# Layer 0: re-timing of the side work (side-bank producers, consumers and the gate's down projection) within the attention steps

A Trainium2 kernel in raw Bass, reviewed for correctness before it was run.

## The reference

~~~python
import numpy as np
import jax
import jax.numpy as jnp
def _softmax(x, axis=-1):
    return jax.nn.softmax(x, axis=axis)
def _gelu(x):
    return jax.nn.gelu(x, approximate=True)
def _silu(x):
    return jax.nn.silu(x)
def _sigmoid(x):
    return jax.nn.sigmoid(x)
def _layernorm(x, axis=-1, eps=1e-05):
    m = jnp.mean(x, axis=axis, keepdims=True)
    v = jnp.var(x, axis=axis, keepdims=True)
    return (x - m) / jnp.sqrt(v + eps)
def _scatter_add(tgt, idx, src, axis=0):
    return tgt.at[idx].add(src)
def _segment_sum(src, seg, n):
    return jax.ops.segment_sum(src, seg, n)
kernel_name = 'mk_recurrent_d2_jaxref_r8_67088a'
def setup_inputs(seed: int=0):
    np.random.seed(seed)
    _w = jnp.asarray
    def _L0_attn_setup():
        import jax, jax.numpy as jnp
        import numpy as np
        B, T, C, H = (2, 256, 128, 16)
        HD = C // H
        key = jax.random.key(seed)
        ks = jax.random.split(key, 10)
        s = 0.02
        x = jax.random.normal(ks[0], (B, T, C), dtype=jnp.float32)
        Wq = jax.random.normal(ks[1], (C, C), dtype=jnp.float32) * s
        bq = jnp.zeros((C,), dtype=jnp.float32)
        Wk = jax.random.normal(ks[2], (C, C), dtype=jnp.float32) * s
        bk = jnp.zeros((C,), dtype=jnp.float32)
        Wv = jax.random.normal(ks[3], (C, C), dtype=jnp.float32) * s
        bv = jnp.zeros((C,), dtype=jnp.float32)
        Wp = jax.random.normal(ks[4], (C, C), dtype=jnp.float32) * s
        bp = jnp.zeros((C,), dtype=jnp.float32)
        resolve_level = jnp.float32(0.7)
        return {'x': x, 'Wq': Wq, 'bq': bq, 'Wk': Wk, 'bk': bk, 'Wv': Wv, 'bv': bv, 'Wp': Wp, 'bp': bp, 'resolve_level': resolve_level}
    _L0_attn_in = _L0_attn_setup()
    def _L0_ffn_setup():
        import jax, jax.numpy as jnp
        import numpy as np
        DIM = 128
        HIDDEN = 384
        SCALE = 1.0 / 127.0
        def _dequant(w_int, dtype):
            return w_int.astype(dtype) * jnp.asarray(SCALE, dtype)
        key = jax.random.key(seed)
        k_x, k_g, k_u, k_d = jax.random.split(key, 4)
        x = jax.random.normal(k_x, (4, 256, DIM), dtype=jnp.float32)
        w_gate = jax.random.randint(k_g, (HIDDEN, DIM), -127, 128, dtype=jnp.int32)
        w_up = jax.random.randint(k_u, (HIDDEN, DIM), -127, 128, dtype=jnp.int32)
        w_down = jax.random.randint(k_d, (DIM, HIDDEN), -127, 128, dtype=jnp.int32)
        return {'x': x, 'w_gate': w_gate, 'w_up': w_up, 'w_down': w_down}
    _L0_ffn_in = _L0_ffn_setup()
    def _L1_attn_setup():
        import jax, jax.numpy as jnp
        import numpy as np
        TRUNC_LEN = 1024
        def _get_k(ab, h_0, l):
            D = h_0.shape[0]
            num_a = ab.shape[0] - D
            N = ab.shape[1]
            L = TRUNC_LEN
            ab_p = jnp.pad(ab, ((0, 0), (1, L - N - 1 + L % 2)))
            ab_p = ab_p.at[:num_a, 0].set(1.0)
            AB = jnp.fft.rfft(ab_p, axis=-1)
            A = AB[:num_a]
            Bn = AB[num_a:]
            R = D // num_a
            A_rep = jnp.repeat(A, R, axis=0)
            K = Bn / A_rep + h_0[:, None].astype(Bn.dtype)
            k = jnp.fft.irfft(K, n=L + L % 2, axis=-1)[:, :l]
            return k
        key = jax.random.key(seed)
        k1, k2, k3 = jax.random.split(key, 3)
        B, L, D, N = (4, TRUNC_LEN, 128, 64)
        u = jax.random.normal(k1, (B, L, D), dtype=jnp.float32)
        ab = jax.random.normal(k2, (2 * D, N), dtype=jnp.float32) * 0.01
        h_0 = jax.random.normal(k3, (D,), dtype=jnp.float32)
        return {'u': u, 'ab': ab, 'h_0': h_0}
    _L1_attn_in = _L1_attn_setup()
    def _L1_ffn_setup():
        import jax, jax.numpy as jnp
        import numpy as np
        TOP_K = 2
        key = jax.random.key(seed)
        ks = jax.random.split(key, 6)
        B, T, H, E, F = (2, 256, 128, 8, 512)
        s = 0.02
        return {'hidden_states': jax.random.normal(ks[0], (B, T, H), dtype=jnp.float32), 'router_w': jax.random.normal(ks[1], (E, H), dtype=jnp.float32) * s, 'w1': jax.random.normal(ks[2], (E, F, H), dtype=jnp.float32) * s, 'b1': jax.random.normal(ks[3], (E, F), dtype=jnp.float32) * s, 'w2': jax.random.normal(ks[4], (E, H, F), dtype=jnp.float32) * s, 'b2': jax.random.normal(ks[5], (E, H), dtype=jnp.float32) * s}
    _L1_ffn_in = _L1_ffn_setup()
    _d = {'L0_attn_x': _L0_attn_in['x'], 'L0_attn_Wq': _L0_attn_in['Wq'], 'L0_attn_bq': _L0_attn_in['bq'], 'L0_attn_Wk': _L0_attn_in['Wk'], 'L0_attn_bk': _L0_attn_in['bk'], 'L0_attn_Wv': _L0_attn_in['Wv'], 'L0_attn_bv': _L0_attn_in['bv'], 'L0_attn_Wp': _L0_attn_in['Wp'], 'L0_attn_bp': _L0_attn_in['bp'], 'L0_attn_resolve_level': _L0_attn_in['resolve_level'], 'L0_ffn_w_gate': _L0_ffn_in['w_gate'], 'L0_ffn_w_up': _L0_ffn_in['w_up'], 'L0_ffn_w_down': _L0_ffn_in['w_down'], 'L1_attn_ab': _L1_attn_in['ab'], 'L1_attn_h_0': _L1_attn_in['h_0'], 'L1_ffn_router_w': _L1_ffn_in['router_w'], 'L1_ffn_w1': _L1_ffn_in['w1'], 'L1_ffn_b1': _L1_ffn_in['b1'], 'L1_ffn_w2': _L1_ffn_in['w2'], 'L1_ffn_b2': _L1_ffn_in['b2']}
    _x0 = _d['L0_attn_x']
    _d['L0_attn_x'] = jax.random.normal(jax.random.fold_in(jax.random.key(seed), 1), (16, 512, 128), dtype=_x0.dtype)
    del _x0
    return _d
def reference(L0_attn_x, L0_attn_Wq, L0_attn_bq, L0_attn_Wk, L0_attn_bk, L0_attn_Wv, L0_attn_bv, L0_attn_Wp, L0_attn_bp, L0_attn_resolve_level, L0_ffn_w_gate, L0_ffn_w_up, L0_ffn_w_down, L1_attn_ab, L1_attn_h_0, L1_ffn_router_w, L1_ffn_w1, L1_ffn_b1, L1_ffn_w2, L1_ffn_b2):
    def _L0_attn_ref(x, Wq, bq, Wk, bk, Wv, bv, Wp, bp, resolve_level):
        import jax, jax.numpy as jnp
        import numpy as np
        B, T, C, H = (2, 256, 128, 16)
        HD = C // H
        Bx, Tx, Cx = x.shape
        def heads(W, b):
            y = jnp.einsum('btc,dc->btd', x, W) + b
            return y.reshape(Bx, Tx, H, HD).transpose(0, 2, 1, 3)
        q = heads(Wq, bq)
        k = heads(Wk, bk)
        v = heads(Wv, bv)
        scale = 1.0 / jnp.sqrt(jnp.float32(HD))
        attn = jnp.einsum('bhqd,bhkd->bhqk', q, k) * scale
        attn = attn * (0.5 + 0.5 * resolve_level)
        attn = jax.nn.softmax(attn, axis=-1)
        y = jnp.einsum('bhqk,bhkd->bhqd', attn, v)
        y = y.transpose(0, 2, 1, 3).reshape(Bx, Tx, Cx)
        return jnp.einsum('btc,dc->btd', y, Wp) + bp
    def _L0_ffn_ref(x, w_gate, w_up, w_down):
        import jax, jax.numpy as jnp
        import numpy as np
        DIM = 128
        HIDDEN = 384
        SCALE = 1.0 / 127.0
        def _dequant(w_int, dtype):
            return w_int.astype(dtype) * jnp.asarray(SCALE, dtype)
        wg = _dequant(w_gate, x.dtype)
        wu = _dequant(w_up, x.dtype)
        wd = _dequant(w_down, x.dtype)
        gate = jnp.einsum('bsd,hd->bsh', x, wg)
        up = jnp.einsum('bsd,hd->bsh', x, wu)
        h = jax.nn.silu(gate) * up
        return jnp.einsum('bsh,dh->bsd', h, wd)
    def _L1_attn_ref(u, ab, h_0):
        import jax, jax.numpy as jnp
        import numpy as np
        TRUNC_LEN = 1024
        def _get_k(ab, h_0, l):
            D = h_0.shape[0]
            num_a = ab.shape[0] - D
            N = ab.shape[1]
            L = TRUNC_LEN
            ab_p = jnp.pad(ab, ((0, 0), (1, L - N - 1 + L % 2)))
            ab_p = ab_p.at[:num_a, 0].set(1.0)
            AB = jnp.fft.rfft(ab_p, axis=-1)
            A = AB[:num_a]
            Bn = AB[num_a:]
            R = D // num_a
            A_rep = jnp.repeat(A, R, axis=0)
            K = Bn / A_rep + h_0[:, None].astype(Bn.dtype)
            k = jnp.fft.irfft(K, n=L + L % 2, axis=-1)[:, :l]
            return k
        B, l, D = u.shape
        k = _get_k(ab, h_0, l)
        n = 2 * l - l % 2
        Kf = jnp.fft.rfft(k.T, n=n, axis=0)
        Uf = jnp.fft.rfft(u, n=n, axis=1)
        Y = Kf[None, :, :] * Uf
        y = jnp.fft.irfft(Y, n=n, axis=1)[:, :l]
        return y.astype(u.dtype)
    def _L1_ffn_ref(hidden_states, router_w, w1, b1, w2, b2):
        import jax, jax.numpy as jnp
        import numpy as np
        TOP_K = 2
        x = hidden_states
        router_logits = jnp.einsum('bth,eh->bte', x, router_w)
        topk_values, topk_indices = jax.lax.top_k(router_logits, TOP_K)
        topk_weights = jax.nn.softmax(topk_values.astype(jnp.float32), axis=-1).astype(x.dtype)
        h1 = jnp.einsum('bth,efh->btef', x, w1) + b1
        h1 = jax.nn.gelu(h1, approximate=False)
        expert_outputs = jnp.einsum('btef,ehf->bteh', h1, w2) + b2
        gather_idx = topk_indices[..., None]
        topk_expert_outputs = jnp.take_along_axis(expert_outputs, gather_idx, axis=2)
        mixed_output = jnp.sum(topk_expert_outputs * topk_weights[..., None], axis=2)
        return mixed_output
    x = L0_attn_x
    xn = _layernorm(x, axis=-1)
    s = _L0_attn_ref(xn, L0_attn_Wq, L0_attn_bq, L0_attn_Wk, L0_attn_bk, L0_attn_Wv, L0_attn_bv, L0_attn_Wp, L0_attn_bp, L0_attn_resolve_level)
    g = _silu(_L0_ffn_ref(xn, L0_ffn_w_gate, L0_ffn_w_up, L0_ffn_w_down))
    x = x + s * g
    xn = _layernorm(x, axis=-1)
    s = _L1_attn_ref(xn, L1_attn_ab, L1_attn_h_0)
    g = _silu(_L1_ffn_ref(xn, L1_ffn_router_w, L1_ffn_w1, L1_ffn_b1, L1_ffn_w2, L1_ffn_b2))
    x = x + s * g
    return x
_drawn_inputs = setup_inputs
def setup_inputs(seed=0):
    import zlib
    import numpy as np
    out = dict(_drawn_inputs(seed))
    spreads = {'L0_attn_bq': (0.0, 0.8),
     'L0_attn_bk': (0.0, 2.0),
     'L0_attn_bv': (0.0, 0.1),
     'L0_attn_bp': (0.0, 0.1)}
    factors = {'L0_attn_Wq': 8.0,
     'L0_attn_Wk': 8.0,
     'L1_attn_ab': 8.0,
     'L1_attn_h_0': 8.0,
     'L1_ffn_router_w': 8.0,
     'L1_ffn_w1': 8.0,
     'L1_ffn_b1': 8.0,
     'L1_ffn_w2': 8.0,
     'L1_ffn_b2': 21.505}
    for name, (base, spread) in spreads.items():
        noise = np.random.default_rng([zlib.crc32(name.encode()), seed]).standard_normal(out[name].shape)
        drawn = base * np.exp(spread * noise) if base else spread * noise
        out[name] = jnp.asarray(drawn.astype(out[name].dtype))
    for name, factor in factors.items():
        out[name] = (out[name] * factor).astype(out[name].dtype)
    return out
~~~

## The kernel before

This version passed the check below.

Parts that the change does not touch are left out, as marked.

~~~python
import numpy as np
import concourse.bass as bass
from concourse import mybir
from contextlib import ExitStack
FP32 = mybir.dt.float32
FP32R = mybir.dt.float32r
INT32 = mybir.dt.int32
ALU = mybir.AluOpType
ACT = mybir.ActivationFunctionType
AX = mybir.AxisListType
B, T, C = 16, 512, 128
TT = T // 128
EPS = 1e-5
H, HD = 16, 8
HG = 4
NG = H // HG
GR = HG * HD
VW = 32
VG = HG * VW + 2
FFN = 384
FC = FFN // 128
STEPS = NG * TT
HALF = STEPS // 2
AHEAD = 12
FILL = 384
WAKE = 14
class Resident:
    def __init__(self, nc, ctx):
        self.x = ctx.enter_context(nc.sbuf_tensor("x_all", [128, B * TT, C], FP32))
        self.xn = ctx.enter_context(nc.sbuf_tensor("xn_all", [128, B * TT, C], FP32))
        self.ident = ctx.enter_context(nc.sbuf_tensor("ident", [128, 128], FP32))
# ... lines 32 to 39 left out
def layer0(nc, res, dram, load_early):
    with ExitStack() as ctx:
        def sb(name, shape, dt=FP32):
            return ctx.enter_context(nc.sbuf_tensor(name, shape, dt))
        def sem(name):
            return ctx.enter_context(nc.semaphore(name))
# ... lines 46 to 48 left out
        bp_row = sb("bp_row", [128, C])
        wg, wu, wd = sb("wg", [C, FFN]), sb("wu", [C, FFN]), sb("wd", [128, FC, C])
        minus_half = sb("minus_half", [128, TT])
        stats = [sb(f"stats{k}", [128, TT, 6]) for k in range(2)]
# ... lines 53 to 56 left out
        xn = sb("xn", [128, TT, C])
        xnT = sb("xnT", [C, T])
        q_full, k_full = (sb(n, [128, T]) for n in ("q_full", "k_full"))
        q_hi, q_lo, k_hi, k_lo = (sb(n, [128, T], FP32R) for n in ("q_hi", "q_lo", "k_hi", "k_lo"))
# ... lines 61 to 71 left out
        silu_g, up = ([sb(f"{n}{p}", [128, T]) for p in range(2)] for n in ("silu_g", "up"))
        hT = sb("hT", [128, FC, T])
        tanh_z = sb("tanh_z", [128, TT, C])
        gate = [sb(f"gate{p}", [128, TT, C]) for p in range(2)]
        s_out = sb("s_out", [128, TT, C])
        def ps(name, shape):
            return ctx.enter_context(nc.psum_tensor(name, shape, FP32))
# ... lines 79 to 87 left out
        xn_ready = [sem("xn_ready"), sem("xn_out_ready")]
        side_ready, side_free = sem("side_ready"), sem("side_free")
        hi_ready, lo_ready, tanh_ready, h_ready = sem("hi_ready"), sem("lo_ready"), sem("tanh_ready"), sem("h_ready")
        parts_stored = sem("parts_stored")
        qk_loaded = [sem(f"qk_loaded{p}") for p in range(2)]
# ... lines 93 to 96 left out
        y_evacuated, y_moved, den_inverted, yT_ready = sem("y_evacuated"), sem("y_moved"), sem("den_inverted"), sem("yT_ready")
        den_stored, den_gathered, inverse_stored, inverse_spread = (
            sem(n) for n in ("den_stored", "den_gathered", "inverse_stored", "inverse_spread"))
        biased, gated, x1_ready = sem("biased"), sem("gated"), sem("x1_ready")
        def wait(eng, s, v):
            if not isinstance(v, int) or v > 0:
                eng.wait_ge(s, v)
        def h_before(b, f):
            return FC * b + {0: 0, 1: 2 - FC, 2: 1}[f]
        def exps(b, s, i):
            return HG * (STEPS * b + s) + i + 1
        def max_pairs(b, s, u):
            return 2 * (STEPS * b + s + AHEAD) + u + 1
        def qk_landed(b, p):
            return 2 * 16 * ((b - p) // 2 + 1) if isinstance(b, int) else 2 * 8 * (b - p) + 2 * 16
        SIDE = ["v", "g0", "u0", "g1", "u1", "max1", "g2", "u2", "xnT", "proj", "q", "k", "max0", None, None, "down"]
        OF = {"xnT": 2, "q": 2, "k": 2, "proj": -1, "max1": 0}
        HEAD_SIDE = ["bias", "xnT", "q", "k", "v", "g0", "u0", "g1", "u1", "g2", "u2", "down", "max0", "xnT", "q", "k"]
        HEAD_FIRST = 4
        def of(what):
            return OF.get(what, 1)
        def has_side(b, s):
            what = SIDE[s]
            if what is None:
                return False
            return not isinstance(b, int) or 0 <= b + of(what) < B
        def side(b, s):
            if isinstance(b, int):
                return len(HEAD_SIDE) + sum(has_side(a, t) for a in range(b) for t in range(STEPS)) + sum(has_side(b, t) for t in range(s))
            full = sum(w is not None for w in SIDE)
            return side(1, 0) - full + full * b + sum(w is not None for w in SIDE[:s])
        def side_of(b, what):
            return side(b, SIDE.index(what))
        def k_made(b):
            if isinstance(b, int) and b < 2:
                return (HEAD_SIDE.index("k") if b == 0 else len(HEAD_SIDE) - 1) + 1
            return side_of(b - 2, "k") + 1
        def max_group(s):
            return s + AHEAD >= STEPS, (s + AHEAD) % STEPS // TT, s % TT
        def max_pair(u):
            return 2 - 2 * u
        def has_max(b, s):
            return not (isinstance(b, int) and b == B - 1 and max_group(s)[0])
        def bodies(one):
            one(0, 0)
# ... lines 142 to 146 left out
        def tiles(b):
            return slice(TT * b, TT * b + TT) if isinstance(b, int) else bass.ds(TT * b, TT)
        def tile(b, t):
            return slice(TT * b + t, TT * b + t + 1) if isinstance(b, int) else bass.ds(TT * b + t, 1)
        def is_first(b):
            return isinstance(b, int) and b == 0
        def exists(b):
            return not isinstance(b, int) or b < B
        LOADS = 16 * (7 + 1 + 3 + 2)
        block = ctx.enter_context(nc.Block())
        @block.sync
        def _(sp):
            x_src = dram["x"].rearrange("b (t p) c -> p (b t) c", p=128)
            sp.dma_start(res.x[:, 0:2 * TT, :], x_src[:, 0:2 * TT, :]).then_inc(x_loaded, 16)
            for dst, src in ((wq, "wqT"), (wk, "wkT"), (wv, "wvT"), (wp, "wpT"), (wg_int, "wgT"), (wu_int, "wuT"),
                             (res.ident, "ident")):
                sp.dma_start(dst[:, :], dram[src]).then_inc(loaded, 16)
            sp.dma_start(wd_int.rearrange("p (f c) -> p f c", f=FC), dram["wdT"].rearrange("(f p) c -> p f c", p=128)).then_inc(loaded, 16)
            for dst, src in ((bq, "bq"), (bk, "bk"), (bv, "bv")):
                sp.dma_start(dst[:, :], dram[src].rearrange("(c a) -> c a", a=1)).then_inc(loaded, 16)
# ... lines 167 to 179 left out
            def load_operands(b, p):
                sp.wait_ge(parts_stored, 4 * 16 * (b + 1) + 32)
                apart(sp, sp_passed)
                for op, parts in ((q_op, "q_parts"), (k_op, "k_parts")):
                    sp.dma_start(op[p][:, :, :].bitcast(FP32), dram[parts].rearrange("(g r) a t -> (r a) g t", r=GR)).then_inc(qk_loaded[p], 16)
            def place_maxima(b, p, half):
                sp.wait_ge(max_rows_ready, 2 * b + half + 1)
                for gg in range(2):
                    sp.dma_start(q_op[p][3::16, 2 * half + gg, :].bitcast(FP32), max_rows[half][2 * HG * gg:2 * HG * gg + 2 * HG, :].bitcast(FP32))\
                        .then_inc(max_rows_loaded[half], 16)
            def move_y(b, half):
                sp.wait_ge(y_evacuated, 2 * b + half + 1)
                if half == 0:
                    wait(sp, yT_ready, b)
                sp.dma_start(dram["dens"][half, :, :, :].rearrange("g i t -> i g t"), y_raw[1::16, :]).then_inc(den_stored, 16)
                for gg in range(2):
                    g = 2 * half + gg
                    sp.dma_start(y_rows[GR * g:GR * g + GR, :], y_raw[2 * gg::4, :]).then_inc(y_moved, 16)
            def spread_inverses(b):
# ... lines 199 to 222 left out
            def one(b, par):
                if exists(b + 1):
                    if not is_first(b):
                        sp.wait_ge(exp_scores, exps(b - 1, STEPS - 1, HG - 1))
                        apart(sp, sp_passed)
                    load_operands(b + 1, 1 - par)
# ... lines 229 to 246 left out
        def _(pool):
# ... lines 248 to 254 left out
            def normalise(n, b, k):
                if k == 0 and not is_first(b):
                    pool.wait_ge(side_free, xn_turned(b - 1))
                    apart(pool, pool_passed)
                pool.wait_ge(var_ready[k], n + 1)
# ... lines 260 to 267 left out
            def split(b):
                for n, (full, hi, lo) in enumerate(((q_full, q_hi, q_lo), (k_full, k_hi, k_lo))):
                    pool.wait_ge(side_free, k_made(b) - 1 + n)
                    apart(pool, pool_passed)
                    pool.wait_ge(parts_stored, 4 * 16 * b + 32)
# ... lines 273 to 276 left out
            def hidden(b, f, ups):
                pool.wait_ge(side_free, ups)
                pool.tensor_tensor(hT[:, f, :], silu_g[f % 2][:, :], up[f % 2][:, :], ALU.mult).then_inc(h_ready, 1)
            def normalise_y(b):
                pool.wait_ge(y_moved, NG * 16 * (b + 1))
# ... lines 282 to 284 left out
            def gate_out(b, par, projected):
                pool.wait_ge(side_free, projected)
                pool.tensor_tensor(s_out[:, :, :], s_out[:, :, :], bp_row[:, None, :].broadcast_to([128, TT, C]), ALU.add).then_inc(biased, 1)
                pool.wait_ge(biased, b + 1)
# ... lines 289 to 295 left out
            for f in range(FC):
                hidden(0, f, HEAD_SIDE.index(f"u{f}") + 1)
            split(1)
            def one(b, par):
                if exists(b + 2):
                    normalise(b + 2, b + 2, 0)
                if exists(b + 1):
                    hidden(b + 1, 0, side_of(b, "u0") + 1)
                    hidden(b + 1, 1, side_of(b, "u1") + 1)
                if not is_first(b):
                    normalise_y(b - 1)
                if exists(b + 1):
                    hidden(b + 1, 2, side_of(b, "u2") + 1)
                if not is_first(b):
                    gate_out(b - 1, 1 - par, side_of(b, "proj") + 1)
                if exists(b + 2):
                    split(b + 2)
                if not is_first(b):
                    normalise(b - 1, b - 1, 1)
            one.engine = pool
            bodies(one)
            normalise_y(B - 1)
            gate_out(B - 1, (B - 1) % 2, side(B - 1, STEPS) + 1)
            normalise(B - 1, B - 1, 1)
        @block.vector
        def _(dve):
# ... lines 322 to 334 left out
            def maximum(u, count, group, t):
                head = HG * (group % 2) + max_pair(u)
                dve.wait_ge(max_scores, count)
                dve.tensor_reduce(row_max[group // 2][:, t, head:head + 2], ps_max[u][:, :, :], AX.X, ALU.max)\
                   .then_inc(max_done, 1)
            def maxima_parts(n, half, tiles_done, rows_made):
                dve.wait_ge(max_done, tiles_done)
                wait(dve, side_ready, rows_made)
                dve.tensor_copy(max_parts[:, :, :, 0], row_max[half][:, :, :]).then_inc(max_hi_ready, 1)
                dve.wait_ge(max_hi_ready, n + 1)
                dve.tensor_tensor(max_parts[:, :, :, 1], row_max[half][:, :, :], max_parts[:, :, :, 0].bitcast(FP32), ALU.subtract)\
                   .then_inc(max_parts_ready, 1)
            def from_side(what, b, par, n):
                if what[0] == "g":
                    dve.wait_ge(tanh_ready, 4 * b + int(what[1]) + 1)
                    wait(dve, h_ready, h_before(b, int(what[1])))
                    dve.scalar_tensor_tensor(silu_g[int(what[1]) % 2][:, :], tanh_g[:, :], 1.0, ps_side[:, :], ALU.add, ALU.mult).then_inc(side_free, 1)
                elif what == "down":
                    dve.wait_ge(tanh_ready, 4 * b + 4)
                    dve.scalar_tensor_tensor(gate[par][:, :, :], tanh_z[:, :, :], 1.0, side_by_token, ALU.add, ALU.mult).then_inc(side_free, 1)
            def invert(b):
                dve.wait_ge(den_gathered, 16 * (b + 1))
# ... lines 357 to 369 left out
            dve.tensor_scalar(wu[:, :], wu_int[:, :], unit, None, ALU.mult)
            dve.tensor_scalar(wd[:, :, :], wd_int.rearrange("p (f c) -> p f c", f=FC), unit, 0.5, ALU.mult, ALU.mult)
            dve.tensor_scalar(wp[:, :], wp[:, :], 0.5, None, ALU.mult)
            dve.tensor_scalar(bp_row[:, :], bp_row[:, :], 0.5, None, ALU.mult)
# ... lines 374 to 377 left out
            dve.wait_ge(side_ready, 1)
            dve.tensor_tensor(bp_row[:, :], ps_side[:, 0:C], bp_row[:, :], ALU.add).then_inc(side_free, 1)
            for n in range(AHEAD):
                for u in range(2):
                    maximum(u, 2 * n + u + 1, n // TT, n % TT)
                if n == HALF - 1:
                    maxima_parts(0, 0, 2 * HALF, 0)
                at = HEAD_FIRST + n
                from_side(HEAD_SIDE[at], 1 if at > HEAD_SIDE.index("max0") else 0, 0, at)
            for at in range(HEAD_FIRST + AHEAD, len(HEAD_SIDE)):
                from_side(HEAD_SIDE[at], 1, 0, at)
            def one(b, par):
                for s in range(STEPS):
                    def pair_max(u):
                        if has_max(b, s):
                            _, group, t = max_group(s)
                            maximum(u, max_pairs(b, s, u), group, t)
                    if s == SIDE.index("max1"):
                        before = HEAD_SIDE.index("max0") + 1 if is_first(b) else side_of(b - 1, "max0") + 1
                        maxima_parts(2 * b + 1, 1, 2 * (STEPS * b + STEPS), before)
                    if s == SIDE.index("max0") and exists(b + 1):
                        maxima_parts(2 * b + 2, 0, 2 * (STEPS * b + STEPS + HALF), side_of(b, "max1") + 1)
                    pair_max(0)
                    if s == 0 and not is_first(b):
                        from_side("down", b, par, side(b, 0) - 1)
                    elif s > 0 and has_side(b, s - 1):
                        what = SIDE[s - 1]
                        from_side(what, b + of(what), par if of(what) % 2 == 0 else 1 - par, side(b, s - 1))
                    if s == 2 and exists(b + 2):
                        norm_stats(b + 2, b + 2, 0, (0, 1))
                    if s == 13 and not is_first(b):
                        dve.wait_ge(x1_ready, b)
                        norm_stats(b - 1, b - 1, 1, (0, 1))
                    pair_max(1)
                    if s == 2 and exists(b + 2):
                        norm_stats(b + 2, b + 2, 0, (2, 3))
                    if s == 3 and exists(b + 2):
                        norm_moments(b + 2, 0)
                    if s == 13 and not is_first(b):
                        norm_stats(b - 1, b - 1, 1, (2, 3))
                    if s == 14 and not is_first(b):
                        norm_moments(b - 1, 1)
                    if s == 4 and not is_first(b):
                        invert(b - 1)
            dve.wait_ge(x_loaded, 32)
# ... lines 423 to 430 left out
        def _(act):
            def from_side(what, b, par, n):
                if what == "bias":
                    return
                act.wait_ge(side_ready, n + 1)
                if what == "xnT":
                    act.activation(xnT[:, :], ps_side[:, :], ACT.Copy).then_inc(side_free, 1)
                elif what in ("q", "k"):
                    full, bias = (q_full, bq) if what == "q" else (k_full, bk)
                    wait(act, lo_ready, 2 * b)
                    act.activation(full[:, :], ps_side[:, :], ACT.Identity, bias=bias[:, 0:1]).then_inc(side_free, 1)
                elif what == "proj":
                    wait(act, x1_ready, b)
                    act.activation(s_out[:, :, :], side_by_token, ACT.Copy).then_inc(side_free, 1)
                elif what == "v":
                    if isinstance(b, int) and b == 0:
                        act.wait_ge(frames_loaded, 16 * 2 * TT)
                    frames = v_aug[par][:, :, :, :].rearrange("p t g w -> p (t g) w")[:, :, 0:HG * VW]
                    act.activation(frames.rearrange("p n (i d k) -> p n i d k", i=HG, k=4)[:, :, :, :, 0],
                                   ps_side[:, :].rearrange("p (n i d) -> p n i d", i=HG, d=HD), ACT.Copy).then_inc(side_free, 1)
                elif what[0] == "u":
                    wait(act, h_ready, h_before(b, int(what[1])))
                    act.activation(up[int(what[1]) % 2][:, :], ps_side[:, :], ACT.Copy).then_inc(side_free, 1)
                elif what[0] == "g":
                    act.activation(tanh_g[:, :], ps_side[:, :], ACT.Tanh, scale=0.5).then_inc(tanh_ready, 1)
                elif what == "down":
                    act.activation(tanh_z[:, :, :], side_by_token, ACT.Tanh, scale=0.5).then_inc(tanh_ready, 1)
                elif what[0:3] == "max":
                    half = int(what[3])
                    wait(act, max_rows_loaded[half], 2 * 16 * b)
                    act.activation(max_rows[half][:, :], ps_side[0:4 * HG, :], ACT.Copy).then_inc(side_free, 1)
                    act.wait_ge(side_free, n + 1)
                    act.sem_inc(max_rows_ready, 1)
            act.wait_ge(weights_ready, 1)
            for n, what in enumerate(HEAD_SIDE):
                later = n > HEAD_SIDE.index("max0")
                from_side(what, 1 if later else 0, 1 if later else 0, n)
            def exponential(b, s, i):
                act.wait_ge(exp_scores, exps(b, s, i))
                wait(act, pv_done, STEPS * b + s - 1)
                act.activation(probs[s % 2][:, i, :], ps_exp[i % 2][:, :], ACT.Exp).then_inc(exp_done, 1)
            def evacuate_y(b, half):
                act.wait_ge(pv_done, STEPS * b + HALF * half + HALF)
                wait(act, y_moved, 2 * 16 * (2 * b + half))
                wait(act, den_stored, 16 * (2 * b + half))
                act.activation(y_raw[:, :], ps_y[:, :], ACT.Copy).then_inc(y_evacuated, 1)
            def one(b, par):
                for s in range(STEPS):
                    exponential(b, s, 0)
                    exponential(b, s, 1)
                    if s == 0 and not is_first(b):
                        from_side("down", b, par, side(b, 0) - 1)
                    elif s > 0 and has_side(b, s - 1):
                        what = SIDE[s - 1]
                        from_side(what, b + of(what), par if of(what) % 2 == 0 else 1 - par, side(b, s - 1))
                    exponential(b, s, 2)
                    exponential(b, s, 3)
                    if s == HALF:
                        evacuate_y(b, 0)
                    elif s == 0 and not is_first(b):
                        evacuate_y(b - 1, 1)
            one.engine = act
            bodies(one)
            evacuate_y(B - 1, 1)
            from_side("proj", B - 1, (B - 1) % 2, side(B - 1, STEPS))
        @block.tensor
        def _(pe):
            def wide(out, lhsT, rhs):
                return pe.matmul(out, lhsT, rhs, start=True, stop=True)
            def down(third):
                for t, f in [(t, f) for t in range(TT) for f in range(FC)][TT * third:TT * third + TT]:
                    last = pe.matmul(side_by_token[:, t, :], hT[:, f, 128 * t:128 * t + 128], wd[:, f, :], start=(f == 0), stop=(f == FC - 1))
                return last
            def begin_down(b, n, third):
                if third == 0:
                    wait(pe, side_free, n)
                    pe.wait_ge(h_ready, FC * (b + 1))
                down(third)
            def keep_awake():
                wide(ps_side[:, 0:FILL], wg[:, 0:128], wu[:, 0:FILL])
            def to_side(what, b, par, n):
                if what != "down":
                    wait(pe, side_free, n)
                if what == "bias":
                    pe.wait_ge(weights_ready, 1)
                    last = wide(ps_side[:, 0:C], bv_wide[:, :], wp[:, :])
                elif what == "xnT":
                    if isinstance(n, int) and n < len(HEAD_SIDE):
                        keep_awake()
                    pe.wait_ge(xn_ready[0], b + 1)
                    for t in range(TT):
                        last = pe.transpose(side_by_token[:, t, :], xn[:, t, :], res.ident[:, :])
                elif what in ("q", "k"):
                    last = wide(ps_side[:, :], (wq if what == "q" else wk)[:, :], xnT[:, :])
                elif what == "v":
                    for t in range(TT):
                        last = wide(side_by_token[:, t, :], xnT[:, 128 * t:128 * t + 128], wv[:, :])
                elif what[0] in "gu":
                    f = int(what[1])
                    last = wide(ps_side[:, :], (wg if what[0] == "g" else wu)[:, 128 * f:128 * f + 128], xnT[:, :])
                elif what == "down":
                    last = down(2)
                elif what == "proj":
                    pe.wait_ge(yT_ready, b + 1)
                    for t in range(TT):
                        last = wide(side_by_token[:, t, :], yT[:, 128 * t:128 * t + 128], wp[:, :])
                elif what[0:3] == "max":
                    if isinstance(n, int) and n < len(HEAD_SIDE):
                        keep_awake()
                    pe.wait_ge(max_parts_ready, 2 * b + int(what[3]) + 1)
                    for t in range(TT):
                        last = pe.transpose(ps_side[0:4 * HG, 128 * t:128 * t + 128],
                                            max_parts[:, t, :, :].bitcast(FP32).rearrange("p h k -> p (h k)"), res.ident[:, :])
                last.then_inc(side_ready, 1)
            def rows(i):
                return slice(VW * i, VW * i + VW)
            def scores_for_max(p, group, t, u, count):
# ... lines 548 to 568 left out
            for n in range(HEAD_FIRST):
                to_side(HEAD_SIDE[n], 0, 0, n)
            pe.wait_ge(side_free, HEAD_FIRST)
            for _ in range(WAKE):
                keep_awake()
            for n in range(AHEAD):
                if n == 0:
                    pe.wait_ge(qk_loaded[0], qk_landed(0, 0))
                for u in range(2):
                    scores_for_max(0, n // TT, n % TT, u, 2 * n + u + 1)
                at = HEAD_FIRST + n
                if HEAD_SIDE[at] not in ("max0", "xnT"):
                    pe.wait_ge(side_free, at)
                    keep_awake()
                later = at > HEAD_SIDE.index("max0")
                if HEAD_SIDE[at] == "down":
                    begin_down(0, at, 0)
                    begin_down(0, at, 1)
                to_side(HEAD_SIDE[at], 1 if later else 0, 0, at)
            for at in range(HEAD_FIRST + AHEAD, len(HEAD_SIDE)):
                to_side(HEAD_SIDE[at], 1, 0, at)
            def one(b, par):
                for s in range(STEPS):
                    def pair_max(u):
                        if has_max(b, s):
                            following, group, t = max_group(s)
                            p = 1 - par if following else par
                            if u == 0 and t == 0 and group == 0:
                                pe.wait_ge(qk_loaded[p], qk_landed(b + 1 if following else b, p))
                            scores_for_max(p, group, t, u, max_pairs(b, s, u))
                    if s % HALF == 0:
                        pe.wait_ge(max_rows_loaded[s // HALF], 2 * 16 * (b + 1))
                    def second_group():
                        score_for_exp(b, par, s, 2)
                        score_for_exp(b, par, s, 3)
                        pair_max(1)
                    def values():
                        if s:
                            weigh_values(b, par, s - 1)
                        elif not is_first(b):
                            weigh_values(b - 1, 1 - par, STEPS - 1)
                        else:
                            pe.wait_ge(side_free, side(0, 0))
                            keep_awake()
                            keep_awake()
                    score_for_exp(b, par, s, 0)
                    score_for_exp(b, par, s, 1)
                    pair_max(0)
                    late = s in (0, SIDE.index("max1")) and is_first(b)
                    if late:
                        values()
                    if s in (STEPS - 3, STEPS - 2) and has_side(b, STEPS - 1):
                        begin_down(b + 1, side(b, STEPS - 1), s - (STEPS - 3))
                    elif has_side(b, s):
                        what = SIDE[s]
                        if what == "max1" and is_first(b):
                            wait(pe, side_free, side(b, s))
                            keep_awake()
                            keep_awake()
                        to_side(what, b + of(what), par if of(what) % 2 == 0 else 1 - par, side(b, s))
                    elif not exists(b + 1):
                        wait(pe, side_free, side(b, s))
                        keep_awake()
                    second_group()
                    if not late:
                        values()
            one.engine = pe
            bodies(one)
            weigh_values(B - 1, (B - 1) % 2, STEPS - 1)
            to_side("proj", B - 1, (B - 1) % 2, side(B - 1, STEPS))
BF16 = mybir.dt.bfloat16
L = 1024
TAPS = 64
FT = L // 2 // 128
E, F = 8, 512
FE = F // 128
KPAD = 128
CG = 4
def transform_tables():
    f = np.arange(L // 2 + 1)
    j = np.arange(1, TAPS + 1)[:, None]
    fwd = np.stack([np.cos(2 * np.pi * j * f / L), -np.sin(2 * np.pi * j * f / L)], 1)
# ... lines 651 to 656 left out
N_TOK = B * T
UNIT = 256
REGION = N_TOK + UNIT
ROW = C + 4
MAX_UNITS = 2 * N_TOK // UNIT + E
SORTED = E * REGION + MAX_UNITS * UNIT
Y_ROWS = 2 * N_TOK + E * UNIT
def place_tables():
# ... lines 665 to 667 left out
    parts = (np.tile(np.arange(E), (128, 1)), np.tile(np.arange(E) * REGION, (128, 1)), token,
# ... lines 669 to 672 left out
class RouteTables:
    def __init__(self, nc, ctx):
        def sb(name, shape):
            return ctx.enter_context(nc.sbuf_tensor(name, shape, FP32))
# ... lines 677 to 682 left out
        self.loaded = ctx.enter_context(nc.semaphore("tables_loaded"))
        self.LOADS = 16 * 6
    def load(self, sp, dram):
        for dst, src in ((self.taps, "abT"), (self.fwd, "fwd"), (self.rw, "rwT"),
                         (self.tables, "place_tables"), (self.before, "earlier")):
            sp.dma_start(dst[:, :] if len(dst.shape) == 2 else dst[:, :, :], dram[src]).then_inc(self.loaded, 16)
        sp.dma_start(self.h0[:, :], dram["h0"].rearrange("(c a) -> c a", a=1)).then_inc(self.loaded, 16)
class ExpertWeights:
    def __init__(self, nc, ctx):
        self.w1 = ctx.enter_context(nc.sbuf_tensor("w1", [C, E, F], FP32))
        self.w2 = ctx.enter_context(nc.sbuf_tensor("w2", [128, E, FE, C], FP32))
        self.b1 = ctx.enter_context(nc.sbuf_tensor("b1", [128, E, FE], FP32))
        self.b2 = ctx.enter_context(nc.sbuf_tensor("b2", [128, E, C], FP32))
        self.loaded = ctx.enter_context(nc.semaphore("weights_loaded"))
# ... lines 697 to 702 left out
def route_and_convolve(nc, res, dram, s_all, early, weights):
    with ExitStack() as ctx:
        def sb(name, shape, dt=FP32):
            return ctx.enter_context(nc.sbuf_tensor(name, shape, dt))
        def ps(name, shape):
            return ctx.enter_context(nc.psum_tensor(name, shape, FP32))
        def sem(name):
            return ctx.enter_context(nc.semaphore(name))
# ... lines 711 to 725 left out
        NQ = C // CG
# ... lines 727 to 739 left out
        FILL = E * UNIT // 128
# ... lines 741 to 771 left out
        STEPS_R = 10
        SCATTERS = 2 * TT
# ... lines 774 to 777 left out
        def tiles(b):
            return slice(TT * b, TT * b + TT) if isinstance(b, int) else bass.ds(TT * b, TT)
        def at(q):
            return slice(CG * q, CG * q + CG) if isinstance(q, int) else bass.ds(CG * q, CG)
        ROUTED, PER = 6, 3
# ... lines 783 to 880 left out
        def _(pe):
# ... lines 882 to 902 left out
            def product(q, p):
                pe.wait_ge(picked_in, q + 1)
                pe.wait_ge(toep_loaded[p], 16 * (q // 2 + 1) if isinstance(q, int) else 8 * (q - p) + 16)
                wait(pe, time_copied, q - 1)
                for u in range(TT // 2):
# ... lines 908 to 1112 left out
def experts(nc, res, dram, ends, weights):
    with ExitStack() as ctx:
        def sb(name, shape, dt=FP32):
            return ctx.enter_context(nc.sbuf_tensor(name, shape, dt))
        def sem(name):
            return ctx.enter_context(nc.semaphore(name))
# ... lines 1119 to 1126 left out
        ps_x = ctx.enter_context(nc.psum_tensor("ps_unit_x", [128, UNIT], FP32))
        ps_h = [ctx.enter_context(nc.psum_tensor(f"ps_h{f}", [128, 512], FP32)) for f in range(FE)]
        ps_o = [ctx.enter_context(nc.psum_tensor(f"ps_o{i}", [128, 512], FP32)) for i in range(2)]
# ... lines 1130 to 1142 left out
        def _(sp):
            def load(row):
                for i in range(2):
                    at = slice(row + 128 * i, row + 128 * i + 128) if isinstance(row, int) else bass.ds(row + 128 * i, 128)
                    sp.dma_start(rows[i][:, :], dram["sorted"][at, :]).then_inc(x_loaded, 16)
            first = ends[sp]
            for e in range(E):
# ... lines 1150 to 1155 left out
        def _(pe):
# ... lines 1157 to 1161 left out
            def one(e, n):
                pe.wait_ge(copied, n + 2)
                for f in range(FE):
                    pe.wait_ge(h_ready, FE * n + f + 1)
                    pe.matmul(ps_h[f][:, 0:UNIT], w1[:, e, 128 * f:128 * f + 128], xT[:, :], start=True, stop=True).then_inc(h_scores, 1)
                turn(n + 1)
                for i in range(2):
                    pe.wait_ge(biased_ready[i], n + 1)
                    for f in range(FE):
                        if i == 0:
                            pe.wait_ge(h_ready, FE * (n + 1) + f + 1)
                        last = pe.matmul(ps_o[i][:, 0:C], hidden[:, f, 128 * i:128 * i + 128], w2[:, e, f, :],
                                         start=(f == 0), stop=(f == FE - 1))
# ... lines 1175 to 1179 left out
        def _(act):
            act.sem_inc(h_ready, FE)
            act.wait_ge(weights.loaded, weights.LOADS)
            def one(e, n):
                for f in range(FE):
                    act.wait_ge(h_scores, FE * n + f + 1)
                    act.activation(hidden[:, f, :], ps_h[f][:, 0:UNIT], ACT.Gelu, bias=b1[:, e, f:f + 1]).then_inc(h_ready, 1)
            over_units(act, one)
        @block.vector
# ... lines 1189 to 1225 left out
def combine(nc, res, dram, s_all):
    with ExitStack() as ctx:
        def sb(name, shape, dt=FP32):
            return ctx.enter_context(nc.sbuf_tensor(name, shape, dt))
        def sem(name):
            return ctx.enter_context(nc.semaphore(name))
# ... lines 1232 to 1291 left out
def build(nc, dram):
# ... lines 1293 to 1300 left out
    dram["k_pad"] = nc.dram_tensor("k_pad_scratch", [C, KPAD + T], FP32).ap()
    dram["dens"] = nc.dram_tensor("scratch_dens", [2, 2, HG, T], FP32).ap()
    dram["q_parts"] = nc.dram_tensor("q_parts_scratch", [C, 4, T], FP32).ap()
    dram["k_parts"] = nc.dram_tensor("k_parts_scratch", [C, 4, T], FP32).ap()
    dram["inverses"] = nc.dram_tensor("scratch_inverses", [H, T], FP32).ap()
    dram["sorted"] = nc.dram_tensor("sorted_scratch", [SORTED, ROW], FP32).ap()
    dram["y"] = nc.dram_tensor("y_scratch", [Y_ROWS, C], FP32).ap()
    with ExitStack() as ctx:
# ... lines 1309 to 1311 left out
        s_all = ctx.enter_context(nc.sbuf_tensor("s_all", [128, B * TT, C], FP32))
# ... lines 1313 to 1316 left out
def kernel(**inputs):
# ... lines 1318 to 1321 left out
    for name, value in laid_out({k: np.asarray(v) for k, v in inputs.items()}).items():
        value = np.ascontiguousarray(value)
        arrays[f"in_{name}_dram"] = value
        dram[name] = nc.dram_tensor(f"in_{name}_dram", value.shape, mybir.dt.from_np(value.dtype), kind="ExternalInput").ap()
    dram["out"] = nc.dram_tensor("out_0_dram", (B, T, C), FP32, kind="ExternalOutput").ap()
# ... lines 1327 to 1329 left out
~~~

## The change

The change shortens the time a side result waits in `ps_side`. For the first twelve slots, ScalarE and VectorE now take the result in the same attention step that TensorE makes it, instead of one step later. The down projection moves one slot earlier and is cut into two halves of six matmuls, so each block's side work ends inside its own trip. In late steps, and in steps without side work, TensorE weighs the values first so that the exponentials are fed without a gap.

~~~diff
--- before.py
+++ after.py
@@ -108,9 +108,10 @@
         def max_pairs(b, s, u):
             return 2 * (STEPS * b + s + AHEAD) + u + 1
         def qk_landed(b, p):
             return 2 * 16 * ((b - p) // 2 + 1) if isinstance(b, int) else 2 * 8 * (b - p) + 2 * 16
-        SIDE = ["v", "g0", "u0", "g1", "u1", "max1", "g2", "u2", "xnT", "proj", "q", "k", "max0", None, None, "down"]
+        SIDE = ["v", "g0", "u0", "g1", "u1", "max1", "g2", "u2", "xnT", "proj", "q", "k", "max0", None, "down", None]
+        EARLY = 12
         OF = {"xnT": 2, "q": 2, "k": 2, "proj": -1, "max1": 0}
         HEAD_SIDE = ["bias", "xnT", "q", "k", "v", "g0", "u0", "g1", "u1", "g2", "u2", "down", "max0", "xnT", "q", "k"]
         HEAD_FIRST = 4
         def of(what):
@@ -391,19 +392,18 @@
                     def pair_max(u):
                         if has_max(b, s):
                             _, group, t = max_group(s)
                             maximum(u, max_pairs(b, s, u), group, t)
-                    if s == SIDE.index("max1"):
+                    if s == SIDE.index("max1") - 1:
                         before = HEAD_SIDE.index("max0") + 1 if is_first(b) else side_of(b - 1, "max0") + 1
                         maxima_parts(2 * b + 1, 1, 2 * (STEPS * b + STEPS), before)
                     if s == SIDE.index("max0") and exists(b + 1):
                         maxima_parts(2 * b + 2, 0, 2 * (STEPS * b + STEPS + HALF), side_of(b, "max1") + 1)
                     pair_max(0)
-                    if s == 0 and not is_first(b):
-                        from_side("down", b, par, side(b, 0) - 1)
-                    elif s > 0 and has_side(b, s - 1):
-                        what = SIDE[s - 1]
-                        from_side(what, b + of(what), par if of(what) % 2 == 0 else 1 - par, side(b, s - 1))
+                    at = s if s < EARLY else s - 1
+                    if (s < EARLY or at >= EARLY) and has_side(b, at):
+                        what = SIDE[at]
+                        from_side(what, b + of(what), par if of(what) % 2 == 0 else 1 - par, side(b, at))
                     if s == 2 and exists(b + 2):
                         norm_stats(b + 2, b + 2, 0, (0, 1))
                     if s == 13 and not is_first(b):
                         dve.wait_ge(x1_ready, b)
@@ -477,13 +477,12 @@
             def one(b, par):
                 for s in range(STEPS):
                     exponential(b, s, 0)
                     exponential(b, s, 1)
-                    if s == 0 and not is_first(b):
-                        from_side("down", b, par, side(b, 0) - 1)
-                    elif s > 0 and has_side(b, s - 1):
-                        what = SIDE[s - 1]
-                        from_side(what, b + of(what), par if of(what) % 2 == 0 else 1 - par, side(b, s - 1))
+                    at = s if s < EARLY else s - 1
+                    if (s < EARLY or at >= EARLY) and has_side(b, at):
+                        what = SIDE[at]
+                        from_side(what, b + of(what), par if of(what) % 2 == 0 else 1 - par, side(b, at))
                     exponential(b, s, 2)
                     exponential(b, s, 3)
                     if s == HALF:
                         evacuate_y(b, 0)
@@ -496,17 +495,16 @@
         @block.tensor
         def _(pe):
             def wide(out, lhsT, rhs):
                 return pe.matmul(out, lhsT, rhs, start=True, stop=True)
-            def down(third):
-                for t, f in [(t, f) for t in range(TT) for f in range(FC)][TT * third:TT * third + TT]:
+            def down(half):
+                for t, f in [(t, f) for t in range(TT) for f in range(FC)][6 * half:6 * half + 6]:
                     last = pe.matmul(side_by_token[:, t, :], hT[:, f, 128 * t:128 * t + 128], wd[:, f, :], start=(f == 0), stop=(f == FC - 1))
                 return last
-            def begin_down(b, n, third):
-                if third == 0:
-                    wait(pe, side_free, n)
-                    pe.wait_ge(h_ready, FC * (b + 1))
-                down(third)
+            def begin_down(b, n):
+                wait(pe, side_free, n)
+                pe.wait_ge(h_ready, FC * (b + 1))
+                down(0)
             def keep_awake():
                 wide(ps_side[:, 0:FILL], wg[:, 0:128], wu[:, 0:FILL])
             def to_side(what, b, par, n):
                 if what != "down":
@@ -528,9 +526,9 @@
                 elif what[0] in "gu":
                     f = int(what[1])
                     last = wide(ps_side[:, :], (wg if what[0] == "g" else wu)[:, 128 * f:128 * f + 128], xnT[:, :])
                 elif what == "down":
-                    last = down(2)
+                    last = down(1)
                 elif what == "proj":
                     pe.wait_ge(yT_ready, b + 1)
                     for t in range(TT):
                         last = wide(side_by_token[:, t, :], yT[:, 128 * t:128 * t + 128], wp[:, :])
@@ -581,10 +579,9 @@
                     pe.wait_ge(side_free, at)
                     keep_awake()
                 later = at > HEAD_SIDE.index("max0")
                 if HEAD_SIDE[at] == "down":
-                    begin_down(0, at, 0)
-                    begin_down(0, at, 1)
+                    begin_down(0, at)
                 to_side(HEAD_SIDE[at], 1 if later else 0, 0, at)
             for at in range(HEAD_FIRST + AHEAD, len(HEAD_SIDE)):
                 to_side(HEAD_SIDE[at], 1, 0, at)
             def one(b, par):
@@ -610,29 +607,36 @@
                         else:
                             pe.wait_ge(side_free, side(0, 0))
                             keep_awake()
                             keep_awake()
+                    def side_work():
+                        if s == SIDE.index("down") - 1 and has_side(b, s + 1):
+                            begin_down(b + 1, side(b, s))
+                        elif has_side(b, s):
+                            what = SIDE[s]
+                            if what == "max1" and is_first(b):
+                                wait(pe, side_free, side(b, s))
+                                keep_awake()
+                                keep_awake()
+                            to_side(what, b + of(what), par if of(what) % 2 == 0 else 1 - par, side(b, s))
+                        elif not exists(b + 1):
+                            wait(pe, side_free, side(b, s))
+                            keep_awake()
                     score_for_exp(b, par, s, 0)
                     score_for_exp(b, par, s, 1)
                     pair_max(0)
-                    late = s in (0, SIDE.index("max1")) and is_first(b)
-                    if late:
+                    if is_first(b) and s in (0, SIDE.index("max1")):
                         values()
-                    if s in (STEPS - 3, STEPS - 2) and has_side(b, STEPS - 1):
-                        begin_down(b + 1, side(b, STEPS - 1), s - (STEPS - 3))
-                    elif has_side(b, s):
-                        what = SIDE[s]
-                        if what == "max1" and is_first(b):
-                            wait(pe, side_free, side(b, s))
-                            keep_awake()
-                            keep_awake()
-                        to_side(what, b + of(what), par if of(what) % 2 == 0 else 1 - par, side(b, s))
-                    elif not exists(b + 1):
-                        wait(pe, side_free, side(b, s))
-                        keep_awake()
-                    second_group()
-                    if not late:
+                        side_work()
+                        second_group()
+                    elif s < EARLY and has_side(b, s):
+                        side_work()
+                        second_group()
                         values()
+                    else:
+                        values()
+                        second_group()
+                        side_work()
             one.engine = pe
             bodies(one)
             weigh_values(B - 1, (B - 1) % 2, STEPS - 1)
             to_side("proj", B - 1, (B - 1) % 2, side(B - 1, STEPS))
~~~

## The check

The check is the build for the chip, then a run in the instruction-level simulator with its race detector on. The run must end, and the outputs must be finite and agree with the reference within bounds. The ways it can end:

A. it passes
B. a data race: two accesses to the same memory (SBUF, PSUM or DRAM) that nothing orders, a PSUM bank conflict among them
C. a semaphore race: a wait that different increments can meet, or an increment or clear that is not ordered with a wait and can change what the wait sees
D. deadlock or hang: instructions wait on each other for ever, whether the build finds the cycle, the simulator stops, or the run times out
E. NaN or inf turns up in an output or on the way
F. wrong values: finite, but they differ from the reference by more than the check allows
G. a read of memory that was never written or still holds another tile's data, or an access out of bounds
H. the build refuses the kernel: no space, an operand or instruction that the hardware rules do not allow, or a check of the builder such as low-precision accumulation
I. the chip stops the program with an error

## The review, before the run

**Side counts.** `SIDE` still has 14 entries that are not `None`, so `full` is 14, `side(1, 0)` is 16+13 = 29, and the symbolic form gives 29 at b=1. Consumers take slots 0..11 at s=0..11, nothing at s=12, slot 12 at s=13, `None` at s=14 and `down` at s=15. Each item is taken once, in order. Safe.

**Down.** `begin_down(b + 1, side(b, s))` at s=13 waits on the same count as slot 14, because slot 13 is `None`. The halves cut the twelve matmuls at a tile boundary (t=0,1, then t=2,3). Nothing else writes `ps_side` between them. Safe.

**gate and tanh_z.** `gate[1 - par]` is now written at s=15 of trip b. Its last reader is `gate_out(b - 1, 1 - par, ...)`. VectorE has already passed `dve.wait_ge(x1_ready, b)` at s=13. `tanh_ready` still reaches 4(b+1)+4. Safe.

**Maxima.** `maxima_parts(2 * b + 1, 1, ...)` now runs at s=4 and needs 2(16b+16) `max_done`. VectorE has issued 2(16b+4+12) by then, exactly enough. `max_parts` is still guarded by `side_ready`, and `max_rows` by `max_rows_loaded`. Safe.

**Cycles.** `max0` is made at the end of step 12 and taken in ScalarE's step 13. TensorE issues `second_group()` before `begin_down`, so exponentials 2 and 3 are not starved. For s<12, the side item precedes `second_group()` on TensorE and sits between exponentials 1 and 2 on ScalarE. No cycle found.

**silu_g, up, hT, xnT, q_full, s_out.** Their guards are explicit waits on `h_ready`, `lo_ready`, `x1_ready`, or the `side_ready` of a later TensorE item. They do not depend on the consumer's step.

**v_aug: the least trusted place.** Slot 0 is `v` with offset 1, so trip b writes block b+1's values into `v_aug[1 - par]`. Block b-1 used the same buffer. Its last reader is `weigh_values(b - 1, 1 - par, STEPS - 1)`, which TensorE runs in `values()` at step 0 of trip b.

ScalarE's `v` branch has no wait of its own for that reader; it waits only for `side_ready`, plus the frames at block 0. The old protection was indirect. `v` was taken at s=1, after `exponential(b, 1, 0)` had executed `wait(act, pv_done, STEPS * b + s - 1)`, which is 16b. That count includes step 15 of block b-1.

Now `v` is taken at s=0. The exponentials before it wait only for 16b-1, which covers block b-1 through step 14. `evacuate_y(b - 1, 1)` waits for 16b but comes after the `v` copy.

TensorE's order does not help. For 1 ≤ b ≤ 14, step 0 takes the branch `elif s < EARLY and has_side(b, s):` and runs `side_work()`, `second_group()`, `values()`. `side_ready` for `v` therefore fires before the last `weigh_values` of block b-1 is even issued.

With b=1, ScalarE needs `pv_done` ≥ 15 and `side_ready` ≥ 30, then overwrites `v_aug[0]` with block 2's values. TensorE still has to read `v_aug[0]` for block 0, step 15, which would make `pv_done` 16. The ScalarE copy covers every (t, g) frame, so it overlaps the last tile and group that the matmul needs.

Nothing orders the read and the write in either direction. TensorE next waits on `side_free` for this item only at step 1. Trip 0 escapes, since it has no earlier block and writes the unused `v_aug[1]`. Trip 1 is the first exposed trip. Without a detector, part of block 0's attention would use block 2's values.

The repair is a `pv_done` ≥ 16b wait before the `v` copy, with `values()` ahead of `side_work()` at step 0. The wait alone would stall ScalarE but not deadlock if `second_group()` needs only exponentials 0 and 1. Taking `v` one step later also works.

Chances: A 5%, B 86%, C 2%, D 3%, E 0.5%, F 3%, G 0.3%, H 0.1%, I 0.1%.

Forecast: B

## The result

The version failed with a data race.

~~~text
RaceCondition: Single-core race (core 0)
WRITE(v_aug0) without proper synchronization with prior op READ(v_aug0) which is PE instruction #355, but this WRITE is only synchronized with PE instructions through #350.
Prior Instruction I-4566 :  PE Matmult wait:S[exp_done]>=R[PE_tmp_4563] out=[dt.float32@ps_y_set:[[512, 32], [1, 512]]] in=[dt.float32@probs1_set:[[2048, 128], [1, 512]], dt.float32@v_aug0_set+1948:[[2080, 128], [1, 32]]] start_tensor_calc=False stop_tensor_calc=True tile_size=(128, 32) tile_position=(0, 0) 
Current Instruction I-2316 : ACT Activation wait:S[side_ready]>=R[Activation_tmp_2313] out=[dt.float32@v_aug0_set:[[2080, 128], [130, 16], [4, 32]]] in=[dt.float32@ps_side_set:[[512, 128], [1, 512]], 0, 1, 0] func=ActivationFunctionType.Copy  update:S[side_free]++1
~~~

## The repair

A later version passed the same check. Against the failing version:

~~~diff
--- before.py
+++ after.py
@@ -103,19 +103,19 @@
                 eng.wait_ge(s, v)
         def h_before(b, f):
             return FC * b + {0: 0, 1: 2 - FC, 2: 1}[f]
         def exps(b, s, i):
             return HG * (STEPS * b + s) + i + 1
         def max_pairs(b, s, u):
             return 2 * (STEPS * b + s + AHEAD) + u + 1
         def qk_landed(b, p):
             return 2 * 16 * ((b - p) // 2 + 1) if isinstance(b, int) else 2 * 8 * (b - p) + 2 * 16
-        SIDE = ["v", "g0", "u0", "g1", "u1", "max1", "g2", "u2", "xnT", "proj", "q", "k", "max0", None, "down", None]
+        SIDE = ["g0", "u0", "g1", "u1", "v", "max1", "g2", "u2", "xnT", "proj", "q", "k", "max0", None, "down", None]
         EARLY = 12
         OF = {"xnT": 2, "q": 2, "k": 2, "proj": -1, "max1": 0}
         HEAD_SIDE = ["bias", "xnT", "q", "k", "v", "g0", "u0", "g1", "u1", "g2", "u2", "down", "max0", "xnT", "q", "k"]
         HEAD_FIRST = 4
         def of(what):
             return OF.get(what, 1)
         def has_side(b, s):
             what = SIDE[s]
             if what is None:
~~~

## Why

**The fault.** The `v` item is slot 0 of `SIDE` with offset 1. In trip b, ScalarE therefore copies block b+1's values into `v_aug[1 - par]`, the buffer that block b-1 used. That buffer's last reader is block b-1's step 15, which TensorE weighs only at step 0 of trip b: `weigh_values(b - 1, 1 - par, STEPS - 1)`.

The `v` branch has no wait of its own for this reader. It relied on the wait in the exponentials: `wait(act, pv_done, STEPS * b + s - 1)`.

- Before the change, `v` was taken at s=1, after a wait for 16b. That count covers block b-1's step 15.
- After it, `at = s if s < EARLY else s - 1` takes `v` at s=0, after a wait for only 16b-1. `evacuate_y(b - 1, 1)` does wait for 16b, but comes after the copy.

Of the copy's links to TensorE, the latest is `side_ready`. On TensorE, step 0 of each later trip that makes `v` takes the branch `elif s < EARLY and has_side(b, s):`, which issues `side_work()`, `second_group()`, `values()`. So `side_ready` fires before the read is issued. TensorE does not wait for the copy's `side_free` until step 1, so the order is open in both directions.

**The tool's numbers.** `weigh_values` and the score helpers are left out above. Suppose they issue four matmuls per step, one per `score_for_exp` and two per `scores_for_max`, and that only matmuls and transposes are counted, from 1.

- The head: 8 for its first four items, 14 wake-ups, 48 maxima scores, 10 `keep_awake`, 34 for its other items. Total 114.
- Trip 0: 64 scores, 64 maxima scores, 62 in `values()`, 38 side. Total 228, so it ends at #342.
- Trip 1, step 0: #343–346 are scores, #347–350 are `v`, #351–354 are `second_group()`, and #355 is the first head of block 0's step 15.

This matches "PE instruction #355" and "only synchronized with PE instructions through #350". The operands agree: `probs1` is 15 % 2. Element offset 1948 is two below 1950 = 3·520 + 3·130, the start of tile 3, group 3. The write `[130, 16], [4, 32]` covers all 16 frames, so it overlaps.

**The repair.** It changes one line: `v` moves from slot 0 to slot 4, behind `g0`, `u0`, `g1` and `u1`. ScalarE now reaches the copy after `exponential(b, 4, 0)` has waited for `pv_done` ≥ 16b+3, which includes the old reader. Slot 0 is now `g0`, which ScalarE writes to `tanh_g`. This is a cure: a real semaphore wait now stands between read and write. By the same arithmetic, slot 1 would already be late enough (not run).

`v` still precedes `xnT` at slot 8, so it reads the right `xnT`. The counts found by `SIDE.index` follow the move by themselves.

**Not involved.** The two-part `down`, its new slot, the earlier `maxima_parts`, and `values()` ahead of `second_group()` in late steps all remain in the version that passed.

**Not settled.** No run shows whether the output would have been wrong, or whether later trips would have been reported too; the code gives trips 2 to 14 the same pattern, and the last trip makes no `v`.

## On a chip

By the code it can do harm: ScalarE may overwrite `v_aug[0]` while TensorE still has to read it, so block 0's last tile and group could mix in block 2's values, depending on timing. The Trainium skill's page "Trainium Architecture — The Big Picture" says that engines run in parallel and synchronise only through semaphores, and no semaphore orders these two accesses; no run on a chip is shown.

## The review in hindsight

The review was right, and the run confirmed the buffer, the two engines and the direction: a ScalarE write of `v_aug0` against a TensorE read.

The deciding step was to ask what had protected `v_aug` when the branch itself held no wait. It found the protection in another helper, `wait(act, pv_done, STEPS * b + s - 1)`, and evaluated it at both steps: 16b at s=1, 16b-1 at s=0. It then checked the remaining orderings. `evacuate_y` comes too late, `side_ready` fires before the read is issued, and `side_free` is waited on only at step 1.

It also named trip 1 as the first exposed trip, which the instruction count supports. Of its suggested repairs, "taking `v` one step later" rests on the same ground as the one that passed.

One sentence is firmer than its evidence: that block 0's attention "would use block 2's values". With the order open, that depends on timing.

## What to carry to other kernels

When a consumer moves to an earlier step, list every buffer it writes and find the wait that protected each one, including waits inside neighbouring helpers that only happened to run first. Evaluate that wait's count at the old and the new step. Here moving from s=1 to s=0 lowered it from 16b to 16b-1 and dropped exactly the last reader. Double buffering alone did not order the two here: the last read of one block was issued in the first step of the next block's trip, the same step in which that buffer was refilled.
